# A change to a kernel

A Trainium2 kernel in raw Bass. Each change is traced through the code before it is run; then its result is given, and at the end why.

## The inputs

From the reference program:

~~~python
kernel_name = 'mk_early_fusion_d1_tok_img1024_r4_d589b7'
~~~

The reference program's inputs, by name, type and shape:

~~~text
x: float32 [32, 96, 96, 3]
txt: float32 [32, 128, 256]
L0_tok_W: float32 [256, 768]
L0_tok_b: float32 [256]
L0_attn_W_Q: float32 [256, 256]
L0_attn_W_K: float32 [256, 256]
L0_attn_W_V: float32 [256, 256]
L0_ffn_g_info: float32 [12, 2, 256]
L0_ffn_W_qkv: float32 [256, 768]
L0_ffn_W_proj: float32 [256, 256]
L0_ffn_b_proj: float32 [256]
~~~

## The kernel

This version passes the check below. Parts that the changes do not touch are left out, as marked.

~~~python
from contextlib import ExitStack
import concourse.bass as bass
from concourse import mybir
F32 = mybir.dt.float32
F16 = mybir.dt.float16
ALU = mybir.AluOpType
ACT = mybir.ActivationFunctionType
AX_X = mybir.AxisListType.X
B, D = 32, 256
NTOK, NTXT = 36, 128
T = NTOK + NTXT
PATCH = 768
H, DH, REG = 16, 16, 5
P = 128
TAIL = T - P
GAP = 64
PT = GAP + TAIL
NPAIR = B // 2
TQ = T + REG
QTAIL = TQ - P
KC = D // P
NE = B * NTOK // P
KE = PATCH // P
# ... lines 24 to 27 left out
KPAD = 192
# ... lines 29 to 32 left out
def need(eng, sem, count):
    if not isinstance(count, int) or count > 0:
        eng.wait_ge(sem, count)
def upto(count, most):
    return min(count, most) if isinstance(count, int) else count
def run_steps(eng, stages, first, loop_from, loop_to, last, unroll):
    def one(step, t, u):
        for lag, total, emit in stages:
            if t is None:
                n = step - lag
                if 0 <= n < total:
                    emit(n, n % unroll, n // unroll)
            else:
                emit(t * unroll + (u - lag), (u - lag) % unroll, t + (u - lag) // unroll)
    for step in range(first, loop_from):
        one(step, None, 0)
    with eng.Fori(loop_from // unroll, loop_to // unroll) as t:
        for u in range(unroll):
            one(None, t, u)
    for step in range(loop_to, last):
        one(step, None, 0)
def fusion_program(nc, xt, txt, w_tok, b_tok, a_wqt, a_wkt, a_wv, f_wqkv, f_wqt, f_g, f_wp, f_bp, consts, consts16, out):
# ... lines 55 to 61 left out
    with ExitStack() as whole:
# ... lines 63 to 69 left out
        wv2 = sb("wv2", [P, KC, D])
        wp = sb("wp", [P, KC, D])
        bp = sb("bp", [P, D])
        ident = con[:, C_ID:C_ID + P]
# ... lines 74 to 77 left out
def first_phase(nc, keep, scratch, xt, txt, w_tok, b_tok, a_wqt, a_wkt, a_wv, f_wqkv, f_wqt, f_g, f_wp, f_bp, consts):
    con, ident16, ident, h0, ht, x2t, wv2, wp, bp = keep
    with ExitStack() as ctx:
# ... lines 81 to 141 left out
        with nc.Block() as block:
            @block.sync
            def _(sp):
# ... lines 145 to 149 left out
                for dst, src in ((wqt, a_wqt), (wkt, a_wkt), (wv, a_wv)):
                    sp.dma_start(dst[:, :, :], src).then_inc(ld_w1, 16)
                sp.dma_start(wqk2[:, :, :], f_wqkv[:, :, 0:2 * D]).then_inc(ld_w2, 16)
                sp.dma_start(wv2[:, :, :], f_wqkv[:, :, 2 * D:3 * D]).then_inc(ld_w2, 16)
                sp.dma_start(wqt2[:, :, :], f_wqt).then_inc(ld_w2, 16)
                sp.dma_start(gcol[:, :], f_g).then_inc(ld_w2, 16)
                sp.dma_start(wp[:, :, :], f_wp).then_inc(ld_w2, 16)
# ... lines 157 to 176 left out
                def store_q(n, k, half):
                    sp.wait_ge(s["q_dup"], 2 * n + 2)
                    for i, src in enumerate((qh, ql)):
                        for c in range(KC):
                            dst = scratch["q"][c * 8:c * 8 + 8, i, :, :, :].rearrange("h d b t -> h d (b t)")
                            sp.dma_start(dst[:, :, bass.ds(n * 2 * TQ, 2 * TQ)],
                                         src[k][:, c, :, :].rearrange("p b t -> p (b t)")).then_inc(st_q[k], 16)
                def store_k(n, k, half):
                    sp.wait_ge(s["k_lo"], n + 1)
                    for i, src in enumerate((kh, kl)):
                        for c in range(KC):
                            dst = scratch["k"][c * 8:c * 8 + 8, i, :, :, :].rearrange("h d b t -> h d (b t)")
                            sp.dma_start(dst[:, :, bass.ds(n * 2 * T, 2 * T)], src[k][:, c, :]).then_inc(st_k[k], 16)
                def store_sim(n, k, half):
                    sp.wait_ge(s["sim_evac"], n + 1)
                    sp.sem_inc(s["sp_turn"], 1)
                    for i in range(2):
                        sp.dma_start(scratch["sim"][i, :, bass.ds(n * 2 * T, 2 * T)],
                                     ss[k][32 * (1 - i):32 * (1 - i) + H, :]).then_inc(st_s[k], 16)
                run_steps(sp, [(-1, NPAIR, load_h), (4, NPAIR, store_q), (4, NPAIR, store_k), (4, NPAIR, store_sim)],
                          -1, 6, 14, NS, 2)
                for j in range(2):
                    sp.wait_ge(st_q[j], 64 * NPAIR // 2)
                    sp.wait_ge(st_k[j], 64 * NPAIR // 2)
                    sp.wait_ge(st_s[j], 32 * NPAIR // 2)
            @block.gpsimd
            def _(pool):
# ... lines 204 to 211 left out
                def rstd(mv, ve, rs, i):
                    def emit(n, k, half):
                        pool.wait_ge(s[f"mv{i}_done"], (n + 1) * 3)
                        pool.sem_inc(s["pool_turn"], 1)
                        pool.tensor_scalar(ve[:, :], mv[:, :, 1], EPS, 1.0, ALU.add, ALU.mult).then_inc(s[f"ve{i}_done"], 1)
                        pool.wait_ge(s[f"ve{i}_done"], n + 1)
                        pool.tensor_tensor(rs[:, :], ve[:, :], mhalf[:, :], ALU.pow).then_inc(s[f"rs{i}_done"], 1)
                        pool.wait_ge(s[f"rs{i}_done"], n + 1)
                    return emit
                def register_copies(n, k, half):
                    pool.wait_ge(s["q_lo"], n + 1)
                    pool.sem_inc(s["pool_turn"], 1)
                    for i, t in enumerate((qh[k], ql[k])):
                        t3 = t[:, :, :, :].rearrange("p c b t -> p (c b) t")
                        pool.tensor_copy(t3[:, :, T:TQ], t3[:, :, 0:REG]).then_inc(s["q_dup"], 1)
                        pool.wait_ge(s["q_dup"], 2 * n + i + 1)
                        pool.sem_inc(s["pool_turn"], 1)
# ... lines 229 to 231 left out
            def _(pe):
                pe.wait_ge(ld_w0, 48)
                for n in range(NE):
# ... lines 235 to 237 left out
                    for c in range(KE):
                        mm = pe.matmul(pP[:, n % 2, 0:D], xi[n % 3][:, c, :], wt[:, c, :], start=(c == 0), stop=(c == KE - 1))
                    mm.then_inc(s["e_done"], 1)
                pe.wait_ge(ld_w1, 48)
                for i in range(KC):
                    for c in range(KC):
                        mm = pe.matmul(pV[:, 0, i * D:(i + 1) * D], wqt[:, c, i * P:(i + 1) * P], wkt[:, c, :],
                                       start=(c == 0), stop=(c == KC - 1))
                mm.then_inc(s["wqk_done"], 1)
# ... lines 247 to 249 left out
                for i in range(KC):
                    for c in range(KC):
                        mm = pe.matmul(pS[:, i * H:(i + 1) * H], wqt2[:, c, i * P:(i + 1) * P], gblk[:, c, :],
                                       start=(c == 0), stop=(c == KC - 1))
                mm.then_inc(s["wg_done"], 1)
# ... lines 255 to 257 left out
                def transpose_in(x, done):
                    for c in range(KC):
                        for j in range(3):
                            w = PT if j == 2 else P
                            mm = pe.transpose(pT[:, c, j * P:j * P + w], x[0:w, j, c * P:(c + 1) * P], ident[0:w, 0:w])
                    mm.then_inc(s[done], 1)
                def t1(n, k, half):
                    pe.wait_ge(s["x1_ready"], 3 * n + 3)
                    need(pe, s["x2t_ready"], (n - 2) * 2)
                    transpose_in(x1, "t1_done")
                def t2(n, k, half):
                    pe.wait_ge(s["x2_ready"], 3 * n + 3)
                    need(pe, s["x1t_ready"], upto((n + 3) * 2, 2 * NPAIR))
                    transpose_in(x2, "t2_done")
                def qproj(n, k, half):
                    pe.wait_ge(s["x1t_ready"], (n + 1) * 2)
                    need(pe, s["k_lo"], n - 2)
                    for m in range(KC):
                        for c in range(KC):
                            mm = pe.matmul(pP[:, m, 0:2 * T], wqk[:, c, m * P:(m + 1) * P],
                                           x1t[k][:, c, :, :].rearrange("p b t -> p (b t)"), start=(c == 0), stop=(c == KC - 1))
                    mm.then_inc(s["qt_done"], 1)
                def rows_by(lhs, rhs, done):
                    for b in range(2):
                        for c in range(KC):
                            pe.matmul(pV[:, 0, b * D:(b + 1) * D], lhs(b, c, 0, P), rhs(c), start=(c == 0), stop=(c == KC - 1))
                    for b in range(2):
                        w = GAP if b == 0 else TAIL
                        for c in range(KC):
                            mm = pe.matmul(pV[GAP * b:GAP * b + w, 1, 0:D], lhs(b, c, P, w), rhs(c), start=(c == 0), stop=(c == KC - 1))
                    mm.then_inc(s[done], 1)
                def vproj(n, k, half):
                    need(pe, s["h1_done"], (n - 1) * 3)
                    flat = x1t[k][:, :, :, :].rearrange("p c b t -> p c (b t)")
                    rows_by(lambda b, c, t, w: flat[:, c, b * T + t:b * T + t + w], lambda c: wv[:, c, :], "v_done")
                def scores(n, k, half):
                    pe.wait_ge(s["qt_ready"], n + 1)
                    need(pe, s["sm_done"], 3 * n)
                    flat = x1t[k][:, :, :, :].rearrange("p c b t -> p c (b t)")
                    for b in range(2):
# ... lines 298 to 300 left out
                    for b in range(2):
                        w = GAP if b == 0 else TAIL
                        for c in range(KC):
                            mm = pe.matmul(pS[GAP * b:GAP * b + w, 2 * P:2 * P + T], qt[:, c, b * T + P:b * T + P + w],
                                           flat[:, c, b * T:b * T + T], start=(c == 0), stop=(c == KC - 1))
                    mm.then_inc(s["s_done"], 1)
                def ptrans(n, k, half):
                    pe.wait_ge(s["p_ready"], 5 * n + 5)
                    need(pe, s["sim_evac"], n - 1)
                    for b in range(2):
                        pe.transpose(pR[:, b * P:(b + 1) * P], p0[:, b, :], ident)
                    pe.transpose(pR[:, 2 * P:2 * P + PT], p2[0:PT, 0:P], ident[0:PT, 0:PT])
                    pe.transpose(pR[0:PT, 2 * P + PT:2 * P + 2 * PT], p2[0:PT, P:P + PT], ident[0:PT, 0:PT]).then_inc(s["pt_done"], 1)
                def context(n, k, half):
                    pe.wait_ge(s["pts_ready"], (n + 1) * 2)
                    need(pe, s["v_ready"], upto((n + 2) * 2, 2 * NPAIR))
                    for b in range(2):
                        pe.matmul(pV[:, 0, b * D:(b + 1) * D], pts[:, b * P:(b + 1) * P], v0[k][:, b, :], start=True, stop=True)
                    for b in range(2):
                        w = GAP if b == 0 else TAIL
                        pe.matmul(pV[GAP * b:GAP * b + w, 1, 0:D], pts[:, 2 * P + GAP * b:2 * P + GAP * b + w], v0[k][:, b, :],
                                  start=True, stop=False, skip_group_check=True)
                    pe.matmul(pV[0:PT, 1, 0:D], ptt[0:PT, :], vt[k][0:PT, :], start=False, stop=True,
                              skip_group_check=True).then_inc(s["pv_done"], 1)
                def qk_columns(n, col, done):
                    for m in range(KC):
                        for c in range(KC):
                            mm = pe.matmul(pP[:, m, 0:2 * T], wqk2[:, c, col + m * P:col + (m + 1) * P],
                                           x2t[:, c, bass.ds(n * 2 * T, 2 * T)], start=(c == 0), stop=(c == KC - 1))
                    mm.then_inc(s[done], 1)
                def qcols(n, k, half):
                    pe.wait_ge(s["x2t_ready"], (n + 1) * 2)
                    need(pe, s["qt_ready"], upto(n + 3, NPAIR))
                    qk_columns(n, 0, "q_done")
                def kcols(n, k, half):
                    pe.wait_ge(s["q_lo"], n + 1)
                    qk_columns(n, D, "k_done")
                def simparts(n, k, half):
                    pe.wait_ge(s["q_hi"], 2 * n + 2)
                    need(pe, s["pts_ready"], upto((n + 2) * 2, 2 * NPAIR))
                    for c in range(KC):
                        pe.matmul(pR[32:64, 0:2 * T], con[:, C_OB + 32 * c:C_OB + 32 * c + 32], qsq[:, c, :],
                                  start=(c == 0), stop=(c == KC - 1), skip_group_check=True)
# ... lines 344 to 351 stand in the diff
                act.wait_ge(s["wqk_done"], 1)
                nc.scalar.activation(wqk[:, :, :].rearrange("p c d -> p (c d)"), pV[:, 0, :], ACT.Copy, scale=1.0 / 16.0).then_inc(s["wqk_ready"], 1)
                def exps(n, k, half):
                    act.wait_ge(s["nm_ready"], n + 1)
                    need(act, s["pt_done"], n)
# ... lines 357 to 359 left out
                    nc.scalar.activation(p2[0:PT, 0:P], sm[0:PT, 2 * P:3 * P], ACT.Exp, bias=nm[0:PT, 2:3],
                                         accum_out=su[0:PT, 2:3]).then_inc(s["p_ready"], 1)
                    for b in range(2):
                        r = slice(GAP * b, GAP * b + (GAP if b == 0 else TAIL))
                        nc.scalar.activation(p2[r, P + GAP * b:P + GAP * b + TAIL], sm[r, 3 * P:2 * P + T], ACT.Exp, bias=nm[r, 2:3],
                                             accum_out=su[r, 3:4]).then_inc(s["p_ready"], 1)
                def qt_copy(n, k, half):
                    act.wait_ge(s["qt_done"], n + 1)
                    need(act, s["s_done"], n)
                    nc.scalar.activation(qt[:, :, :], pP[:, :, 0:2 * T], ACT.Copy).then_inc(s["qt_ready"], 1)
                def v_copy(n, k, half):
                    act.wait_ge(s["v_done"], n + 1)
                    nc.scalar.activation(v0[k][:, :, :].rearrange("p b d -> p (b d)"), pV[:, 0, :], ACT.Copy).then_inc(s["v_ready"], 1)
                    nc.scalar.activation(vt[k][0:PT, :], pV[0:PT, 1, 0:D], ACT.Copy).then_inc(s["v_ready"], 1)
                def x1t_copy(n, k, half):
                    act.wait_ge(s["t1_done"], n + 1)
                    need(act, s["s_done"], n - 1)
                    nc.scalar.activation(x1t[k][:, :, :, 0:P], pT[:, :, 0:2 * P].rearrange("p c (b t) -> p c b t", b=2),
                                         ACT.Copy).then_inc(s["x1t_ready"], 1)
                    nc.scalar.activation(x1t[k][:, :, :, P:T],
                                         pT[:, :, 2 * P:3 * P].rearrange("p c (b t) -> p c b t", b=2)[:, :, :, 0:TAIL],
                                         ACT.Copy).then_inc(s["x1t_ready"], 1)
                def q_high(n, k, half):
                    act.wait_ge(s["q_done"], n + 1)
                    need(act, st_q[k], half * 64)
                    need(act, s["sim_done"], n)
                    q4 = pP[:, :, 0:2 * T].rearrange("p c (b t) -> p c b t", b=2)
                    nc.scalar.activation(qsq[:, :, :], pP[:, :, 0:2 * T], ACT.Square).then_inc(s["q_hi"], 1)
                    nc.scalar.activation(qh[k][:, :, :, 0:T], q4, ACT.Copy, scale=0.25).then_inc(s["q_hi"], 1)
                def k_high(n, k, half):
                    act.wait_ge(s["k_done"], n + 1)
                    need(act, st_k[k], half * 64)
                    nc.scalar.activation(kh[k][:, :, :], pP[:, :, 0:2 * T], ACT.Copy).then_inc(s["k_hi"], 1)
                def sim_copy(n, k, half):
# ... lines 394 to 400 stand in the diff
                dve.wait_ge(ld_w0, 48)
                dve.tensor_copy(ident16[:, :], ident).then_inc(s["id16_ready"], 1)
                for n in range(NE):
                    dve.wait_ge(s["e_done"], n + 1)
                    if n >= 3:
                        dve.wait_ge(st_he[n % 3], 16 * (n // 3))
                    dve.tensor_tensor(he[n % 3][:, :], pP[:, n % 2, 0:D], bt[:, :], ALU.add).then_inc(s["e_evac"], 1)
# ... lines 408 to 414 left out
                for c in range(KC):
                    dve.tensor_scalar(gblk[:, c, :], con[:, C_OB + 32 * c:C_OB + 32 * c + H], gn[:, c:c + 1], None,
# ... lines 417 to 419 left out
                dve.tensor_copy(wg[:, :, 0:H], pS[:, 0:KC * H].rearrange("p (c h) -> p c h", c=KC)).then_inc(s["wg_ready"], 1)
                def rows(n, j):
                    return h0[:, bass.ds(n * 2 + j, 1), :].rearrange("p a d -> p (a d)") if j < 2 else \
                        ht[0:PT, bass.ds(n, 1), :].rearrange("p a d -> p (a d)")
                def width(j):
                    return PT if j == 2 else P
                def stats(n, st, mv, i):
                    dve.sem_inc(s["dve_turn"], 1)
# ... lines 428 to 430 left out
                    dve.sem_inc(s["dve_turn"], 1)
# ... lines 432 to 438 left out
                def stats1(n, k, half):
                    dve.wait_ge(ld_h[k], half * 96 + 96)
                    stats(n, st1, mv1, 1)
                def norm1(n, k, half):
# ... lines 443 to 445 left out
                def masks(n, k, half):
                    dve.wait_ge(s["s_done"], n + 1)
                    need(dve, s["p_ready"], 5 * n)
                    dve.sem_inc(s["dve_turn"], 1)
                    for j, (c0, w, c) in enumerate(((0, P, C_M0), (P, P, C_M0), (2 * P, T, C_MT))):
                        r = width(j)
                        dve.tensor_tensor_reduce(sm[0:r, c0:c0 + w], pS[0:r, c0:c0 + w], con[0:r, c:c + w], 1.0, -3e38,
                                                 ALU.add, ALU.max, mx[0:r, j:j + 1]).then_inc(s["sm_done"], 1)
                    dve.wait_ge(s["sm_done"], 3 * n + 3)
                    dve.tensor_scalar(nm[:, :], mx[:, :], -1.0, None, ALU.mult).then_inc(s["nm_ready"], 1)
                def sums(n, k, half):
                    dve.wait_ge(s["p_ready"], 5 * n + 5)
                    dve.tensor_tensor(su[0:PT, 2:3], su[0:PT, 2:3], su[0:PT, 3:4], ALU.add).then_inc(s["sum_added"], 1)
                    dve.wait_ge(s["sum_added"], n + 1)
                    dve.reciprocal(rsum[:, :], su[:, 0:3]).then_inc(s["rsum_ready"], 1)
                def pts_copy(n, k, half):
                    dve.wait_ge(s["pt_done"], n + 1)
                    need(dve, s["pv_done"], n)
                    dve.tensor_copy(pts[:, :], pR[:, 0:2 * P + PT]).then_inc(s["pts_ready"], 1)
                    dve.tensor_copy(ptt[0:PT, :], pR[0:PT, 2 * P + PT:2 * P + 2 * PT]).then_inc(s["pts_ready"], 1)
                def h1_stats2(n, k, half):
                    dve.wait_ge(s["pv_done"], n + 1)
                    dve.wait_ge(s["rsum_ready"], n + 1)
                    for j in range(3):
                        r = width(j)
                        src = pV[:, 0, j * D:(j + 1) * D] if j < 2 else pV[0:PT, 1, 0:D]
                        dve.scalar_tensor_tensor(out=rows(n, j), in0=src, scalar=rsum[0:r, j:j + 1], in1=rows(n, j),
                                                 op0=ALU.mult, op1=ALU.add).then_inc(s["h1_done"], 1)
                    dve.wait_ge(s["h1_done"], 3 * n + 3)
                    stats(n, st2, mv2, 2)
                def norm2(n, k, half):
                    dve.wait_ge(s["rs2_done"], n + 1)
                    need(dve, s["t2_done"], n)
                    normalise(n, x2, mv2, rs2, "x2_ready")
                def x2t_copy(n, k, half):
# ... lines 481 to 483 left out
                    dve.tensor_copy(pair[:, :, :, P:T],
                                    pT[:, :, 2 * P:3 * P].rearrange("p c (b t) -> p c b t", b=2)[:, :, :, 0:TAIL]).then_inc(s["x2t_ready"], 1)
                def q_low(n, k, half):
                    dve.wait_ge(s["q_hi"], 2 * n + 2)
                    q4 = pP[:, :, 0:2 * T].rearrange("p c (b t) -> p c b t", b=2)
                    dve.scalar_tensor_tensor(out=ql[k][:, :, :, 0:T], in0=q4, scalar=0.25, in1=qh[k][:, :, :, 0:T],
                                             op0=ALU.mult, op1=ALU.subtract).then_inc(s["q_lo"], 1)
# ... lines 491 to 498 stand in the diff
    with ExitStack() as ctx:
        def sb(name, shape, dt=F32):
            return ctx.enter_context(nc.sbuf_tensor(name, shape, dt))
        def sem(name):
            return ctx.enter_context(nc.semaphore(name))
        sq = sb("sq", [P, H, QUARTER])
        num = sb("num", [P, H, QUARTER])
        nrm = sb("nrm", [P, H * QUARTER])
        rec = sb("rec", [P, H * QUARTER])
        cos = sb("cos", [P, H, QUARTER])
# ... lines 509 to 521 left out
        ps = ctx.enter_context(nc.psum_tensor("ps_class", [P, 512], F32))
# ... lines 523 to 525 left out
        with nc.Block() as block:
            @block.sync
            def _(sp):
                for i, dst in enumerate((sq, num)):
                    sp.dma_start(dst[:, :, :], scratch["sim"][i, :, :].rearrange("h (p t) -> p h t", t=QUARTER)).then_inc(ld, 16)
# ... lines 531 to 538 left out
            def _(pe):
                pe.wait_ge(dve_step, 8)
                pe.transpose(ps[0:2, 0:P], ext[:, :], ident).then_inc(ext_t, 1)
# ... lines 542 to 544 left out
            def _(dve):
# ... lines 546 to 572 left out
                dve.scalar_tensor_tensor(out=cn[:, :], in0=ca[:, :], scalar=-1.0, in1=nreg, op0=ALU.mult, op1=ALU.add).then_inc(dve_step, 1)
# ... lines 574 to 576 left out
                step(dve.tensor_tensor(ca[:, :], ca[:, :], reg, ALU.add))
# ... lines 578 to 580 left out
def second_phase(nc, keep, scratch, consts16, out):
    con, ident16, ident, h0, ht, x2t, wv2, wp, bp = keep
    with ExitStack() as ctx:
# ... lines 584 to 589 left out
        QW = H * TQ + 32
        qs = [sb(f"qs{j}", [P, QW], F16) for j in range(4)]
        ks = [sb(f"ks{j}", [P, H, KPAD], F16) for j in range(4)]
# ... lines 593 to 596 left out
        em = sb("em", [P, H, TQ])
        et = sb("et", [P, H // 2, TQ])
        xc = [sb(f"xc{j}", [P, KC, 2 * T]) for j in range(2)]
        vm = [sb(f"vm{j}", [P, H, 32]) for j in range(4)]
        vt = [sb(f"vt2_{j}", [P, H, 32]) for j in range(4)]
        os_ = sb("os", [P, 4, TQ])
        rd = sb("rd", [P, 2, H])
        on = sb("on", [P, 2, D])
        OFW = KC * TQ + 24
        of = [sb(f"of{j}", [P, OFW]) for j in range(2)]
        hb = sb("hb", [P, 3, D])
        ot = [sb(f"ot{j}", [P, 3, D]) for j in range(2)]
        pA = [ps(f"pA{j}", [P, 512]) for j in range(2)]
        pB = [ps(f"pB{j}", [P, 512]) for j in range(2)]
        pO = ps("pO", [P, 2, 512])
# ... lines 612 to 618 stand in the diff
        ld_shift = [sem(f"ld_shift{j}") for j in range(4)]
        ld_xc = [sem(f"ld_xc{j}") for j in range(2)]
        st_out = [sem(f"st_out{j}") for j in range(2)]
        def q_head(j, rows, h, c0, w):
            return qs[j][0:rows, h * TQ + c0:h * TQ + c0 + w]
# ... lines 624 to 628 left out
        def tiles(group):
# ... lines 630 to 632 left out
            return [(4 * g + 2 * i + j, GAP * j, i) for i in range(2) for j in range(2)]
        def pair_of(n, half, k):
            return half * 2 + k // 2
        with nc.Block() as block:
            @block.gpsimd
            def _(pool):
                blank = []
                for j in range(4):
                    blank += [(qs[j][64:P, :], 0.0), (qs[j][0:64, H * TQ:QW], 0.0), (ks[j][:, :, :], 0.0),
                              (vm[j][:, :, 16:32], 1.0), (vt[j][:, :, :], 0.0)]
                blank += [(of[j][:, KC * TQ:OFW], 0.0) for j in range(2)]
                for j in range(4):
                    v4 = vt[j][:, :, :].rearrange("p (g e) c -> p g e c", e=2)
                    blank += [(v4[GAP * e:GAP * e + TAIL, :, e, 16:17], 1.0) for e in range(2)]
# ... lines 647 to 649 left out
                def biased(n, k, half):
# ... lines 651 to 654 left out
                    pool.tensor_tensor(hb[:, 0:2, :], h0[:, bass.ds(p * 2, 2), :], bp[:, :].rearrange("p (a d) -> p a d", a=1).broadcast_to([P, 2, D]),
                                       ALU.add).then_inc(s["hb_ready"], 1)
                    pool.wait_ge(s["hb_ready"], 2 * p + 1)
                    pool.tensor_tensor(hb[0:PT, 2, :], ht[0:PT, bass.ds(p, 1), :].rearrange("p a d -> p (a d)"), bp[0:PT, :],
                                       ALU.add).then_inc(s["hb_ready"], 1)
                run_steps(pool, [(3, B, biased)], 2, *LOOP, NSTEP, 4)
            @block.sync
            def _(sp):
                sp.wait_ge(s["set_up"], SETUP + 8)
                for j in range(4):
                    q3 = qs[j][:, 0:H * TQ].rearrange("p (h t) -> p h t", h=H)
                    sp.dma_start(q3[65:66, :, T:TQ], consts16[0:1, 0:H * REG].rearrange("o (h t) -> o h t", h=H)).then_inc(ld_set, 16)
                    sp.dma_start(ks[j][SHIFT_ROW:P, :, 0:T], consts16[1:2, 0:H * T].rearrange("o (h t) -> o h t", h=H)).then_inc(ld_set, 16)
                def load_stack(n, k, half):
# ... lines 669 to 678 left out
                    for i, dst in enumerate((q3[64:66, :, 0:T], ks[k][64:66, :, 0:T])):
                        row = scratch["cls"][2 * i:2 * i + 2, bass.ds(n * T, T)].rearrange("r (a t) -> r a t", a=1)
                        sp.dma_start(dst, row.broadcast_to([2, H, T])).then_inc(ld_stack[k], 16)
                def load_xc(n, k, half):
# ... lines 683 to 686 left out
                    sp.dma_start(xc[k // 2][:, :, :], x2t[:, :, bass.ds(p * 2 * T, 2 * T)]).then_inc(ld_xc[k // 2], 16)
                def load_shift(n, k, half):
                    sp.wait_ge(s["mt_evac"], 2 * n + 2)
# ... lines 690 to 692 left out
                    for e in range(2):
                        sp.dma_start(q4[SHIFT_ROW:P, :, e, P:TQ], mrt[k % 2][:, GAP * e:GAP * e + QTAIL]).then_inc(ld_shift[k], 16)
                def store_out(n, k, half):
# ... lines 696 to 698 left out
                    pp = k // 2
                    sp.wait_ge(s["out_ready"], 3 * p + 3)
                    sp.dma_start(out[bass.ds(p * 2, 2), 0:P, :].rearrange("b t d -> t b d"), ot[pp][:, 0:2, :]).then_inc(st_out[pp], 16)
                    for b in range(2):
                        sp.dma_start(out[bass.ds(p * 2 + b, 1), P:T, :].rearrange("b t d -> t (b d)"),
                                     ot[pp][GAP * b:GAP * b + TAIL, 2, :]).then_inc(st_out[pp], 16)
                run_steps(sp, [(-1, B, load_stack), (0, B, load_xc), (1, B, load_shift), (3, B, store_out)], -1, 4, 28, NSTEP, 4)
                for j in range(2):
                    sp.wait_ge(st_out[j], 48 * NPAIR // 2)
            @block.tensor
            def _(pe):
                pe.wait_ge(ld_set, 128)
                pe.wait_ge(s["set_up"], SETUP + 8)
                def logits(pD, group, n, k, rows, shifted):
                    for h, at, slot in tiles(group):
                        if shifted:
                            lhs = ks[k][:, h, P:KPAD] if group[0] else ks[k][:, h, 0:P]
                            rhs = q_head(k, P, h, 0, TQ)
                        else:
                            lhs = q_head(k, rows, h, P, GAP) if group[0] else q_head(k, rows, h, 0, P)
                            rhs = ks[k][0:rows, h, 0:T]
                        w = TQ if shifted else T
                        m = GAP if group[0] else P
                        mm = pe.matmul(pD[at:at + m, slot * w:(slot + 1) * w], lhs, rhs, start=True, stop=True)
                    return mm
                def a_group(i):
                    def emit(n, k, half):
                        if i == 0:
                            pe.wait_ge(ld_stack[k], half * 112 + 112)
                        need(pe, s["a_max"], NG * n + i - 1)
                        logits(pA[i % 2], GROUPS[i], n, k, SHIFT_ROW, False).then_inc(s["a_done"], 1)
                    return emit
                def b_group(i):
                    def emit(n, k, half):
                        if i == 0:
                            pe.wait_ge(ld_shift[k], half * 48 + 48)
                        need(pe, s["e_ready"], NG * n + i - 1)
                        logits(pB[i % 2], GROUPS[i], n, k, P, True).then_inc(s["b_done"], 1)
                    return emit
# ... lines 738 to 746 stand in the diff
                            dst = pO[32 * q:32 * q + 32, a // 2, (a % 2) * TQ:(a % 2 + 1) * TQ]
                            pe.matmul(dst, vm[k][:, h, :], em[:, h, :], start=True, stop=False, skip_group_check=True)
                        for q in range(4):
                            h = 4 * a + q
                            dst = pO[32 * q:32 * q + 32, a // 2, (a % 2) * TQ:(a % 2 + 1) * TQ]
                            mm = pe.matmul(dst, vt[k][:, h, :], et[:, h // 2, :], start=False, stop=True, skip_group_check=True)
                        mm.then_inc(s["pv_done"], 1)
                    return emit
# ... lines 755 to 774 stand in the diff
                def c2(n, k, half):
                    pe.wait_ge(s["on_ready"], 2 * n + 2)
                    for c in range(KC):
# ... lines 778 to 807 stand in the diff
            def _(act):
                act.wait_ge(s["set_up"], SETUP + 8)
                def mt_copy(n, k, half):
                    act.wait_ge(s["mt_done"], n + 1)
                    if not isinstance(n, int) or n >= 2:
# ... lines 813 to 839 stand in the diff
                        act.wait_ge(s["b_done"], NG * n + i + 1)
                        need(act, s["pv_done"], 4 * (n - 1) + i // 3 + 1)
# ... lines 842 to 848 stand in the diff
                dve.wait_ge(s["set_up"], SETUP + 8)
                def a_max(i):
                    tail, g = GROUPS[i]
                    def emit(n, k, half):
                        dve.wait_ge(s["a_done"], NG * n + i + 1)
                        c0 = 16 + 2 * g if tail else 2 * g
                        dve.tensor_reduce(mx[k % 2][:, c0:c0 + 2], pA[i % 2][:, 0:2 * T].rearrange("p (a t) -> p a t", t=T),
                                          AX_X, ALU.max).then_inc(s["a_max"], 1)
                    return emit
                def negate(n, k, half):
# ... lines 859 to 893 stand in the diff
    r = np.arange(P)
    c[:, C_ID:C_ID + P] = np.eye(P)
    c[:, C_M0:C_M0 + P] = np.where(r[None, :] <= r[:, None], 0.0, MASKED)
    query = np.where(r < TAIL, P + r, np.where(r >= GAP, P + r - GAP, T))
    c[:, C_MT:C_MT + T] = np.where(np.arange(T)[None, :] <= query[:, None], 0.0, MASKED)
    c[:, C_BB:C_BB + P] = r[:, None] // DH == r[None, :] // DH
    for k in range(KC):
        c[:, C_OB + 32 * k:C_OB + 32 * k + H] = (k * P + r[:, None]) // DH == np.arange(H)[None, :]
# ... lines 902 to 906 left out
    c[:, C_HALF + 1] = np.where((r >= TAIL) & (r < QTAIL), 0.5, 1.0)
    c16 = np.zeros((2, H * T), np.float16)
    c16[0, 0:H * REG] = CLASS
    c16[1, :] = 1.0
    return c, c16
def kernel(**inputs):
# ... lines 913 to 920 left out
    patches = a["x"].reshape(B, n, side, n, side, 3).transpose(2, 4, 5, 0, 1, 3).reshape(KE, P, NE, P)
# ... lines 922 to 944 left out
~~~

## The check

Each version is built for the chip and then run in the instruction-level simulator with its race detector on. The run must end, and the outputs must be finite and agree with the reference within bounds. A version can fail by a data race, a semaphore race, a deadlock, NaN or inf, wrong values, a read of memory that it has not written, or a refusal by the build. The simulator fills memory that was never written with NaN and refuses most reads of bytes that still belong to an earlier tile. The race detector takes semaphore waits and drains, with what follows from them, as order. Queue order serves between TensorE's matmuls and transposes, except in the row-tile case below; on another engine it does not order a compute instruction's write after an earlier compute instruction's read, whatever the distance. It also counts as data races, when nothing orders them, two engines on one PSUM bank and 32-partition quadrant, reads included; two matmuls from different row tiles of one tiling mode into one bank and quadrant; and two Pool instructions in which different Q7 cores both read or both write the same 16 partitions, the cores being counted from each operand's start partition. A wait on an engine's compute instruction covers its earlier compute instructions. Most reads of SBUF or PSUM bytes last written under another tensor's name are refused, padding included.

## Change 1, to the kernel above

~~~diff
--- before.py
+++ after.py
@@ -344,8 +344,8 @@
                         mm = pe.matmul(pR[0:32, 0:2 * T], wg[:, c, :], x2t[:, c, bass.ds(n * 2 * T, 2 * T)],
                                        start=(c == 0), stop=(c == KC - 1), skip_group_check=True)
                     mm.then_inc(s["sim_done"], 1)
-                run_steps(pe, [(2, NPAIR, qproj), (4, NPAIR, t2), (2, NPAIR, vproj), (1, NPAIR, t1), (4, NPAIR, qcols),
-                               (3, NPAIR, ptrans), (3, NPAIR, context), (4, NPAIR, kcols), (2, NPAIR, scores),
+                run_steps(pe, [(2, NPAIR, vproj), (4, NPAIR, t2), (2, NPAIR, qproj), (1, NPAIR, t1), (3, NPAIR, ptrans),
+                               (4, NPAIR, qcols), (2, NPAIR, scores), (3, NPAIR, context), (4, NPAIR, kcols),
                                (4, NPAIR, simparts)], 0, *LOOP, NS, 2)
             @block.scalar
             def _(act):
@@ -394,7 +394,7 @@
                     act.wait_ge(s["sim_done"], n + 1)
                     need(act, st_s[k], half * 32)
                     nc.scalar.activation(ss[k][:, :], pR[0:64, 0:2 * T], ACT.Copy).then_inc(s["sim_evac"], 1)
-                run_steps(act, [(3, NPAIR, exps), (2, NPAIR, qt_copy), (2, NPAIR, v_copy), (1, NPAIR, x1t_copy), (4, NPAIR, q_high),
+                run_steps(act, [(3, NPAIR, exps), (2, NPAIR, v_copy), (2, NPAIR, qt_copy), (1, NPAIR, x1t_copy), (4, NPAIR, q_high),
                                 (4, NPAIR, k_high), (4, NPAIR, sim_copy)], 0, *LOOP, NS, 2)
             @block.vector
             def _(dve):
@@ -491,8 +491,8 @@
                 def k_low(n, k, half):
                     dve.wait_ge(s["k_hi"], n + 1)
                     dve.tensor_tensor(kl[k][:, :, :], pP[:, :, 0:2 * T], kh[k][:, :, :], ALU.subtract).then_inc(s["k_lo"], 1)
-                run_steps(dve, [(3, NPAIR, masks), (4, NPAIR, x2t_copy), (1, NPAIR, norm1), (3, NPAIR, sums), (3, NPAIR, pts_copy),
-                                (4, NPAIR, q_low), (3, NPAIR, h1_stats2), (0, NPAIR, stats1), (4, NPAIR, k_low), (3, NPAIR, norm2)],
+                run_steps(dve, [(3, NPAIR, masks), (1, NPAIR, norm1), (4, NPAIR, x2t_copy), (3, NPAIR, sums), (3, NPAIR, pts_copy),
+                                (4, NPAIR, q_low), (0, NPAIR, stats1), (3, NPAIR, h1_stats2), (4, NPAIR, k_low), (3, NPAIR, norm2)],
                           0, 6, 16, NS, 2)
 def class_phase(nc, keep, scratch):
     con, ident16, ident = keep[:3]
@@ -612,7 +612,7 @@
         pX = ps("pX", [P, 2, 512])
         pM16 = pX[:, 1, :].bitcast(F16)
         names = ("set_up a_done a_max mh_ready mt_done mt_evac b_done e_ready pv_done os_ready c1_done rd_ready on_ready "
-                 "c2_done of_copied of_ready v_done v_ready f_done hb_ready out_ready").split()
+                 "c2_done of_copied of_ready v_done v_ready f_done hb_ready out_ready pe_turn").split()
         s = {n: sem(n) for n in names}
         ld_set = sem("ld_set")
         ld_stack = [sem(f"ld_stack{j}") for j in range(4)]
@@ -738,9 +738,9 @@
                 def pv_group(a):
                     def emit(n, k, half):
                         if a == 0:
-                            p = pair_of(n, half, k)
-                            pe.wait_ge(s["v_ready"], 6 * p + 6)
-                            need(pe, s["os_ready"], n)
+                            pe.wait_ge(s["v_ready"], 6 * pair_of(n, half, k) + 6)
+                        if a % 2 == 0:
+                            need(pe, s["os_ready"], 2 * n - 1 + a // 2)
                         pe.wait_ge(s["e_ready"], NG * n + 3 * a + 3)
                         for q in range(4):
                             h = 4 * a + q
@@ -755,20 +755,24 @@
                 def max_rows(n, k, half):
                     pe.wait_ge(s["mh_ready"], n + 1)
                     if k % 2 == 0:
-                        need(pe, s["out_ready"], 3 * (pair_of(n, half, k) - 1))
+                        need(pe, s["out_ready"], 3 * (pair_of(n, half, k) - 2) + 1)
                     else:
-                        need(pe, s["v_ready"], 6 * (pair_of(n, half, k) + 1))
+                        pe.wait_ge(s["v_ready"], 6 * pair_of(n, half, k) + 4)
                     pe.transpose(pM16[0:16, 0:P], mh[k % 2][:, 0:16], ident16[:, :])
                     pe.transpose(pM16[0:8, P:2 * P], mh[k % 2][:, 16:24], ident16[:, :]).then_inc(s["mt_done"], 1)
-                def c1(n, k, half):
-                    pe.wait_ge(s["os_ready"], n + 1)
-                    need(pe, s["mt_evac"], upto(2 * n + 6, 2 * B))
-                    if isinstance(n, int) and n == B - 2:
-                        pe.wait_ge(s["out_ready"], 3 * (NPAIR - 1))
-                    if isinstance(n, int) and n == B - 1:
-                        pe.wait_ge(s["of_copied"], n)
+                def c1_first(n, k, half):
+                    pe.wait_ge(s["os_ready"], 2 * n + 2)
+                    if k % 2 == 0:
+                        need(pe, s["out_ready"], 3 * pair_of(n, half, k))
+                    else:
+                        pe.wait_ge(s["v_ready"], upto(6 * (pair_of(n, half, k) + 2), 6 * NPAIR))
+                    need(pe, s["of_copied"], n)
                     for a in range(4):
-                        pe.transpose(pX[:, 0, a * P:(a + 1) * P], os_[:, a, 0:P], ident)
+                        mm = pe.transpose(pX[:, 0, a * P:(a + 1) * P], os_[:, a, 0:P], ident)
+                    mm.then_inc(s["c1_done"], 1)
+                def c1_tail(n, k, half):
+                    pe.wait_ge(s["mt_evac"], upto(2 * n + 6, 2 * B))
+                    pe.sem_inc(s["pe_turn"], 1)
                     for a in range(4):
                         mm = pe.transpose(pX[0:QTAIL, 1, a * P:(a + 1) * P], os_[:, a, P:TQ], ident)
                     mm.then_inc(s["c1_done"], 1)
@@ -778,30 +782,37 @@
                         pe.transpose(pX[:, 0, c * TQ:c * TQ + P], on[:, 0, c * P:(c + 1) * P], ident)
                         mm = pe.transpose(pX[:, 0, c * TQ + P:(c + 1) * TQ], on[0:QTAIL, 1, c * P:(c + 1) * P], ident[0:QTAIL, 0:QTAIL])
                     mm.then_inc(s["c2_done"], 1)
-                def rows_of(lhs, w_, done):
-                    for b in range(2):
+                def rows_of(part, lhs, w_, done):
+                    for b in range(2) if part == 0 else (part - 1,):
+                        w, t, at = (GAP if b == 0 else TAIL, P, GAP * b) if part == 0 else (P, 0, 0)
+                        dst = pX[at:at + w, 1, 0:D] if part == 0 else pX[:, 0, b * D:(b + 1) * D]
                         for c in range(KC):
-                            pe.matmul(pX[:, 0, b * D:(b + 1) * D], lhs(b, c, 0, P), w_[:, c, :], start=(c == 0), stop=(c == KC - 1))
-                    for b in range(2):
-                        w = GAP if b == 0 else TAIL
-                        for c in range(KC):
-                            mm = pe.matmul(pX[GAP * b:GAP * b + w, 1, 0:D], lhs(b, c, P, w), w_[:, c, :], start=(c == 0), stop=(c == KC - 1))
+                            mm = pe.matmul(dst, lhs(b, c, t, w), w_[:, c, :], start=(c == 0), stop=(c == KC - 1))
                     mm.then_inc(s[done], 1)
-                def vproj(n, k, half):
-                    if k % 2 == 1:
-                        return
-                    p, pp = pair_of(n, half, k), k // 2
-                    pe.wait_ge(ld_xc[pp], half * 16 + 16)
-                    pe.wait_ge(s["mt_evac"], 2 * n + 2)
-                    need(pe, s["of_copied"], n - 1)
-                    rows_of(lambda b, c, t, w: xc[pp][:, c, b * T + t:b * T + t + w], wv2, "v_done")
-                def project(n, k, half):
-                    if k % 2 == 0:
-                        return
-                    pe.wait_ge(s["of_ready"], n + 1)
-                    rows_of(lambda b, c, t, w: of[b][:, c * TQ + t:c * TQ + t + w], wp, "f_done")
-                between = {1: [(3, B, pv_group(3)), (1, B, max_rows)], 3: [(3, B, c1)], 4: [(2, B, pv_group(0))], 6: [(3, B, c2)],
-                           7: [(2, B, pv_group(1))], 9: [(1, B, vproj), (3, B, project)], 10: [(2, B, pv_group(2))]}
+                def vproj(part):
+                    def emit(n, k, half):
+                        if k % 2 == 1:
+                            return
+                        pp = k // 2
+                        if part == 0:
+                            pe.wait_ge(ld_xc[pp], half * 16 + 16)
+                            pe.wait_ge(s["mt_evac"], 2 * n + 2)
+                        if part == 1:
+                            need(pe, s["of_copied"], n - 1)
+                        rows_of(part, lambda b, c, t, w: xc[pp][:, c, b * T + t:b * T + t + w], wv2, "v_done")
+                    return emit
+                def project(part):
+                    def emit(n, k, half):
+                        if k % 2 == 0:
+                            return
+                        if part == 0:
+                            pe.wait_ge(s["of_ready"], n + 1)
+                        rows_of(part, lambda b, c, t, w: of[b][:, c * TQ + t:c * TQ + t + w], wp, "f_done")
+                    return emit
+                between = {0: [(3, B, pv_group(3))], 1: [(1, B, max_rows)], 2: [(3, B, c1_first)], 3: [(3, B, c1_tail)],
+                           4: [(2, B, pv_group(0))], 6: [(2, B, pv_group(1))], 7: [(3, B, c2)],
+                           9: [(1, B, vproj(0)), (3, B, project(0)), (2, B, pv_group(2))], 10: [(1, B, vproj(1)), (3, B, project(1))],
+                           11: [(1, B, vproj(2)), (3, B, project(2))]}
                 run_steps(pe, [stage for i in range(NG) for stage in [(2, B, b_group(i)), (0, B, a_group(i))] + between.get(i, [])],
                           0, *LOOP, NSTEP, 4)
             @block.scalar
@@ -813,27 +824,33 @@
                         act.wait_ge(ld_shift[(k - 2) % 4], 48 * (half + 1 if k >= 2 else half))
                     nc.scalar.activation(mr[k % 2][:, :], pM16[0:16, 0:P], ACT.Copy).then_inc(s["mt_evac"], 1)
                     nc.scalar.activation(mrt[k % 2][:, :], pM16[0:8, P:2 * P], ACT.Copy).then_inc(s["mt_evac"], 1)
-                def os_copy(n, k, half):
-                    act.wait_ge(s["pv_done"], 4 * n + 4)
-                    need(act, s["c1_done"], n)
-                    nc.scalar.activation(os_[:, :, :].rearrange("p (i a) t -> p i (a t)", i=2), pO[:, :, 0:2 * TQ], ACT.Copy).then_inc(s["os_ready"], 1)
+                def os_copy(i):
+                    def emit(n, k, half):
+                        act.wait_ge(s["pv_done"], 4 * n + 2 * i + 2)
+                        need(act, s["c1_done"], 2 * n)
+                        nc.scalar.activation(os_[:, 2 * i:2 * i + 2, :].rearrange("p a t -> p (a t)"), pO[:, i, 0:2 * TQ],
+                                             ACT.Copy).then_inc(s["os_ready"], 1)
+                    return emit
                 def of_copy(n, k, half):
                     act.wait_ge(s["c2_done"], n + 1)
                     nc.scalar.activation(of[k % 2][:, 0:KC * TQ], pX[:, 0, 0:KC * TQ], ACT.Copy).then_inc(s["of_copied"], 1)
-                def v_copy(n, k, half):
+                def v_tails(n, k, half):
                     if k % 2 == 1:
                         return
-                    p = pair_of(n, half, k)
-                    act.wait_ge(s["v_done"], p + 1)
+                    act.wait_ge(s["v_done"], 3 * pair_of(n, half, k) + 1)
                     need(act, s["pv_done"], 4 * (n - 2))
-                    for b in range(2):
-                        nc.scalar.activation(vm[k + b][:, :, 0:16], pX[:, 0, b * D:(b + 1) * D].rearrange("p (h d) -> p h d", h=H),
-                                             ACT.Copy).then_inc(s["v_ready"], 1)
                     for b in range(2):
                         src = pX[GAP * b:GAP * b + TAIL, 1, 0:D].rearrange("p (g e d) -> p g e d", e=2, d=DH)
                         dst = vt[k + b][:, :, 0:16].rearrange("p (g e) d -> p g e d", e=2)
                         for e in range(2):
                             nc.scalar.activation(dst[GAP * e:GAP * e + TAIL, :, e, :], src[:, :, e, :], ACT.Copy).then_inc(s["v_ready"], 1)
+                def v_first(n, k, half):
+                    if k % 2 == 1:
+                        return
+                    act.wait_ge(s["v_done"], 3 * pair_of(n, half, k) + 3)
+                    for b in range(2):
+                        nc.scalar.activation(vm[k + b][:, :, 0:16], pX[:, 0, b * D:(b + 1) * D].rearrange("p (h d) -> p h d", h=H),
+                                             ACT.Copy).then_inc(s["v_ready"], 1)
                 def e_group(i):
                     tail, g = GROUPS[i]
                     def emit(n, k, half):
@@ -842,7 +859,8 @@
                         dst = (et if tail else em)[:, 2 * g:2 * g + 2, :].rearrange("p a t -> p (a t)")
                         nc.scalar.activation(dst, pB[i % 2][:, 0:2 * TQ], ACT.Exp).then_inc(s["e_ready"], 1)
                     return emit
-                between = {0: [(1, B, mt_copy)], 1: [(3, B, os_copy)], 6: [(3, B, of_copy)], 9: [(1, B, v_copy)]}
+                between = {0: [(3, B, os_copy(1))], 1: [(1, B, mt_copy)], 7: [(2, B, os_copy(0)), (3, B, of_copy)], 9: [(1, B, v_tails)],
+                           11: [(1, B, v_first)]}
                 run_steps(act, [stage for i in range(NG) for stage in [(2, B, e_group(i))] + between.get(i, [])], 0, *LOOP, NSTEP, 4)
             @block.vector
             def _(dve):
@@ -859,35 +877,44 @@
                     dve.wait_ge(s["a_max"], NG * n + NG)
                     need(dve, s["mt_done"], n - 1)
                     dve.tensor_scalar(mh[k % 2][:, :], mx[k % 2][:, :], -1.0, -CLASS, ALU.mult, ALU.max).then_inc(s["mh_ready"], 1)
-                def norm(n, k, half):
-                    dve.wait_ge(s["c1_done"], n + 1)
-                    need(dve, s["c2_done"], n)
-                    for i, r in ((0, P), (1, QTAIL)):
+                def denominators(i):
+                    def emit(n, k, half):
+                        r = QTAIL if i else P
+                        dve.wait_ge(s["c1_done"], 2 * n + 1 + i)
                         t4 = pX[0:r, i, :].rearrange("p (h e) -> p h e", e=32)
                         dve.reciprocal(rd[0:r, i, :].rearrange("p (h a) -> p h a", a=1), t4[:, :, 16:17]).then_inc(s["rd_ready"], 1)
-                    dve.wait_ge(s["rd_ready"], 2 * n + 2)
-                    for i, r in ((0, P), (1, QTAIL)):
+                    return emit
+                def norm(i):
+                    def emit(n, k, half):
+                        r = QTAIL if i else P
+                        dve.wait_ge(s["rd_ready"], 2 * n + 1 + i)
+                        need(dve, s["c2_done"], n)
                         t4 = pX[0:r, i, :].rearrange("p (h e) -> p h e", e=32)
                         dve.scalar_tensor_tensor(out=on[0:r, i, :].rearrange("p (h d) -> p h d", h=H), in0=t4[:, :, 0:16],
                                                  scalar=con[0:r, C_HALF + i:C_HALF + i + 1],
                                                  in1=rd[0:r, i, :].rearrange("p (h a) -> p h a", a=1).broadcast_to([r, H, DH]),
                                                  op0=ALU.mult, op1=ALU.mult).then_inc(s["on_ready"], 1)
+                    return emit
                 def registers(n, k, half):
                     dve.wait_ge(s["of_copied"], n + 1)
                     o3 = of[k % 2][:, 0:KC * TQ].rearrange("p (c t) -> p c t", c=KC)
                     dve.tensor_tensor(o3[:, :, 0:REG], o3[:, :, 0:REG], o3[:, :, T:TQ], ALU.add).then_inc(s["of_ready"], 1)
-                def residual(n, k, half):
-                    if k % 2 == 0:
-                        return
-                    p, pp = pair_of(n, half, k), k // 2
-                    dve.wait_ge(s["f_done"], p + 1)
-                    dve.wait_ge(s["hb_ready"], 2 * p + 2)
-                    need(dve, st_out[pp], 48 * half)
-                    for j in range(3):
-                        r = PT if j == 2 else P
-                        src = pX[:, 0, j * D:(j + 1) * D] if j < 2 else pX[0:PT, 1, 0:D]
-                        dve.tensor_tensor(ot[pp][0:r, j, :], src, hb[0:r, j, :], ALU.add).then_inc(s["out_ready"], 1)
-                between = {3: [(3, B, norm)], 7: [(3, B, registers)], 10: [(3, B, residual)], 11: [(0, B, negate)]}
+                def residual(tails):
+                    def emit(n, k, half):
+                        if k % 2 == 0:
+                            return
+                        p, pp = pair_of(n, half, k), k // 2
+                        dve.wait_ge(s["f_done"], 3 * p + (1 if tails else 3))
+                        dve.wait_ge(s["hb_ready"], 2 * p + 2)
+                        need(dve, st_out[pp], 48 * half)
+                        if tails:
+                            dve.tensor_tensor(ot[pp][0:PT, 2, :], pX[0:PT, 1, 0:D], hb[0:PT, 2, :], ALU.add).then_inc(s["out_ready"], 1)
+                        else:
+                            for j in range(2):
+                                dve.tensor_tensor(ot[pp][:, j, :], pX[:, 0, j * D:(j + 1) * D], hb[:, j, :], ALU.add).then_inc(s["out_ready"], 1)
+                    return emit
+                between = {3: [(3, B, denominators(0))], 4: [(3, B, norm(0)), (3, B, denominators(1))], 5: [(3, B, norm(1))],
+                           8: [(3, B, registers)], 10: [(3, B, residual(True))], 11: [(0, B, negate), (3, B, residual(False))]}
                 run_steps(dve, [stage for i in range(NG) for stage in [(0, B, a_max(i))] + between.get(i, [])], 0, *LOOP, NSTEP, 4)
 def _constants(np):
     c = np.zeros((P, C_END), np.float32)
~~~

### Trace

1. Hunks in order.
 - Phase 1 `run_steps(pe, ...)`: `vproj` now first and `qproj` third, with `ptrans`, `qcols`, `scores`, `context` reordered. Touches x1t, pV, pP, pS, pR.
 - Phase 1 ScalarE list: `v_copy` ahead of `qt_copy`.
 - Phase 1 VectorE list: `norm1` ahead of `x2t_copy`, `stats1` ahead of `h1_stats2`.
 - Phase 2 names: adds `pe_turn`.
 - `pv_group`: `os_ready` now counts two per n.
 - `max_rows`, `c1_first`, `c1_tail`: new thresholds over pX banks 0 and 1.
 - `rows_of`, `vproj`, `project`: split in three, so `v_done` and `f_done` count three per pair.
 - ScalarE: `os_copy(i)`, `v_tails`, `v_first`. VectorE: `denominators`, `norm(i)`, `residual(tails)`.

2. Phase 1 TensorE list, first trips. `run_steps` emits item n of a stage at step n + lag, in list order.
 - Step 0 has no stage, since the smallest lag is 1.
 - Step 1: only `t1(0)` is in range. It waits `x1_ready` 3 and transposes into pT, then increments `t1_done`.
 - Step 2, new order: `vproj(0)`, then `qproj(0)`, `t1(1)`, `scores(0)`. `t2` has lag 4, so it emits nothing.
 The largest lag is 4, so these early steps lie before the loop for the negative items to be skipped, even though `LOOP` is left out.

3. Question: what makes `vproj(0)` wait for its operand? It reads `flat = x1t[k][...]`, used as `lhs` in `rows_by`. Its only wait is `need(pe, s["h1_done"], (n - 1) * 3)`; for n = 0 the count is -3, and `need` issues nothing. `rows_by` itself holds no wait. The writer of x1t[0] is ScalarE: `act.wait_ge(s["t1_done"], n + 1)`, then two activations that increment `x1t_ready` to 2. The wait on that count stands in `qproj`: `pe.wait_ge(s["x1t_ready"], (n + 1) * 2)`. In the old list `qproj` led the step, so queue order carried the wait to `vproj`. In the new list it comes after.

4. Can another TensorE wait cover it? Before `vproj(0)` the last TensorE wait inside the steps is in `t1(0)`, on `x1_ready`, a VectorE count that precedes the transposes whose result x1t holds. The left-out lines before the steps come before `t1(0)` and cannot wait for a copy that needs `t1_done` from it. `t2` also waits `x1t_ready`, but it is absent at step 2 and follows `vproj` in the list anyway. So TensorE goes from the pT transposes straight to matmuls on x1t[0], while ScalarE, released by the same `t1_done`, starts to write x1t[0]. The Trainium skill's overview states that engines run in parallel and synchronise only by semaphores. Read and write are unordered.

5. Later trips. Step 3, `vproj(1)`: step 2 waited `x1t_ready` 2 in `qproj(0)` and `qt_ready` 1 in `scores(0)`. On ScalarE, step 2 is `v_copy(0)`, `qt_copy(0)`, `x1t_copy(1)`; the copy of pair 1 comes after the covered `qt_copy(0)`. So x1t[1] is unordered too. Step 4, `vproj(2)`: step 3 again ends with `scores(1)` waiting `qt_ready` 2, before `x1t_copy(2)`; unordered as well. A middle trip, n = 8 at step 10: `kcols(5)` at step 9 waits `q_lo` 6, which follows `q_high(5)`, and that sits after `x1t_copy(8)` on ScalarE. There the chain does close. The fault is in the first trips.

6. Phase 1 ScalarE and VectorE lists. `v_copy(n)` waits `v_done` and follows the new TensorE order; no circular wait shows in step 2, since `vproj(0)` waits on nothing. `norm1` before `x2t_copy` has its deciding lines left out. `stats1` before `h1_stats2` uses h0 rows of a different pair, guarded by `ld_h[k]`.

7. Phase 2, pO and os_. `os_copy(i)` reads bank i after `pv_done` 4n + 2i + 2: groups 0 and 1 give 4n + 2 for bank 0, groups 2 and 3 give 4n + 4. `pv_group(0)` needs `os_ready` 2n - 1, `pv_group(2)` needs 2n; n = 1 gives 1 and 2, the copies of item 0. `os_copy` waits `c1_done` 2n, both transposes of the earlier item. The counts close.

8. Phase 2, pX bank 1. `max_rows` for odd n = 1 waits `v_ready` 4, the four tail copies of pair 0, which `v_tails` issues before `v_first`. For n = 4, p = 2, it waits `out_ready` 1, the first increment of `residual(True)` for pair 0. `c1_tail(0)` waits `mt_evac` 6, the evacuation of items 0 to 2, and `max_rows(2)` is emitted at the same step 3 in slot 1 before it. `vproj(0)` part writes bank 1 after `c2` has waited `on_ready` 2n + 2. These close.

9. Phase 2, pX bank 0. `c1_first(1)` at step 4 waits `v_ready` 12, pair 1, whose `vproj` ran at step 3. `c1_first(2)` waits `out_ready` 3, pair 0 complete. Part 1 of `vproj` waits `of_copied` n - 1; `project` waits `of_ready` n + 1, which follows `of_copied`. `denominators(0)` rewrites rd[0] only after `c1_done`, whose transpose follows `c2` of the earlier item and its `on_ready` wait. `pe_turn` is incremented and never waited on. No fault shows.

10. Weighing. The certain finding is steps 3 to 5: `vproj(0)` reads x1t[0] on TensorE with no order against the ScalarE write. It holds on every schedule and comes early in the run. The same early read may also meet NaN-filled SBUF, since nothing printed writes x1t earlier; that consequence is second to the unordered pair the race detector watches. The phase 2 rewrite shows no fault in the printed lines. The forecast is a data race on x1t between TensorE and ScalarE.

Verdict before the run: it fails with a data race (chance of passing: 3 in 100).

### Result

The version failed with a data race.

~~~text
RaceCondition: Single-core race (core 0)
WRITE(x1t0) without proper synchronization with prior op READ(x1t0) which is PE instruction #70, but this WRITE is only synchronized with PE instructions through #69.
Prior Instruction I-865 :  PE Matmult out=[dt.float32@pV_set:[[1024, 128], [1, 256]]] in=[dt.float32@wv_set:[[512, 128], [1, 256]], dt.float32@x1t0_set:[[656, 128], [1, 128]]] start_tensor_calc=True stop_tensor_calc=False tile_size=(128, 128) tile_position=(0, 0) 
Current Instruction I-1501 : ACT Activation wait:S[t1_done]>=1 out=[dt.float32@x1t0_set:[[656, 128], [164, 4], [1, 128]]] in=[dt.float32@pT_set:[[1024, 128], [512, 2], [1, 256]], 0, 1, 0] func=ActivationFunctionType.Copy  update:S[x1t_ready]++1
~~~

## Trying a fix

Steps 3 to 5 found it: PE instruction #70, I-865, is the first matmul of `vproj(0)`, reading `x1t0`; I-1501 is `x1t_copy(0)`, ordered only through #69. `vproj` needs its own `x1t_ready` wait, which keeps the new list; for n = 1 it also covers `v_copy(0)`.

~~~diff
--- before.py
+++ after.py
@@ -288,4 +288,5 @@
                     mm.then_inc(s[done], 1)
                 def vproj(n, k, half):
+                    pe.wait_ge(s["x1t_ready"], (n + 1) * 2)
                     need(pe, s["h1_done"], (n - 1) * 3)
                     flat = x1t[k][:, :, :, :].rearrange("p c b t -> p c (b t)")
~~~

Both copies of pair n stand at step n + 1 on ScalarE and need only `t1(n)` from that step, so the wait adds no cycle. It also puts `vproj(1)` after `v_copy(0)` has read pV, because `x1t_copy(1)` follows it. The printed phase 2 counts close. What remains is a left-out line, such as one in `load_xc`, that still counts `v_done` or `c1_done` the old way. Chance of passing: 88 in 100.

The patched version passed the check.

The run confirms the cause for pair 0 (the patched version was not run on a chip). The patch cures the fault: the matmuls now follow both copies, and the new order of stages stays whole. Only the unsafe start before the copies is given up. The same line serves pairs 1 and 2, which no run tested apart. The forecast's doubt about `load_xc` guessed at left-out lines; the check found no such fault there.

## Why change 1 failed

Where two engines access the same memory and at least one of them writes it, their order has to come from semaphores, directly or through a chain of waits; the Trainium skill's overview states that engines synchronise only through semaphores. Before the change, `(2, NPAIR, qproj)` led the list, so queue order carried its wait to `vproj`. A chip would be harmed too: that page calls unsynchronised access a real hazard, and `vproj(0)` could multiply data not yet copied.

The trace in hindsight. The trace's forecast was right, and step 3 decided it. Step 5 has one false detail: step 3 of the run ends with `context(0)`, not with `scores(1)`. `context(0)` waits `pts_ready` 2 and `v_ready` 4, and `vproj(2)` itself waits `h1_done` 3. No printed line makes any of these follow `x1t_copy(2)`, so the conclusion stands. The message bears out the weighing in step 10: what it reports is the unordered pair, as a write against an earlier read. It does not tell whether that read met NaN. It names only pair 0; the races of step 5 for pairs 1 and 2 follow from the printed waits but were not run separately. Step 6 left `norm1` before `x2t_copy` open on left-out lines; the patched version keeps that order, and the check accepts it. Steps 7 to 9 found no fault in the second phase, whose new waits stand unaltered in the patched version.

To carry over. When stages on one engine's queue are reordered, list for each stage that lost a predecessor which waits, for what it reads and for what it overwrites, it got from that predecessor. Find what orders those accesses now, in the first trips too, where a `need` with a count of zero or less issues no wait.
